# A change to a kernel

A Trainium2 kernel in raw Bass. Each change is traced through the code before it is run; then its result is given, and at the end why.

## The inputs

From the reference program:

~~~python
kernel_name = 'mk_xattn_ffn_d2_seqx_r8_5f6793'
~~~

The reference program's inputs, by name, type and shape:

~~~text
x: float32 [2, 256, 512]
ctx_4096: float32 [2, 512, 512]
mask_BxSxS2_ff0: float32 [2, 256, 512]
L0_xattn_x1_scale: float32 [1]
L0_xattn_x1_zp: float32 [1]
L0_xattn_x2_scale: float32 [1]
L0_xattn_x2_zp: float32 [1]
L0_ffn_w_gate: float32 [1376, 512]
L0_ffn_w_up: float32 [1376, 512]
L0_ffn_w_down: float32 [512, 1376]
L1_xattn_wq: float32 [512, 4096]
L1_xattn_wk: float32 [512, 1024]
L1_xattn_wv: float32 [512, 1024]
L1_xattn_wo: float32 [4096, 512]
L1_ffn_gate_w: float32 [1376, 512]
L1_ffn_up_w: float32 [1376, 512]
L1_ffn_down_w: float32 [512, 1376]
L1_ffn_gate_scale: float32 []
L1_ffn_up_scale: float32 []
L1_ffn_down_scale: float32 []
~~~

## The kernel

This version passes the check below. Parts that the changes do not touch are left out, as marked.

~~~python
from contextlib import ExitStack
import numpy as np
import concourse.bass as bass
from concourse import mybir
ALU = mybir.AluOpType
ACT = mybir.ActivationFunctionType
AX = mybir.AxisListType
F32 = mybir.dt.float32
F32R = mybir.dt.float32r
BF16 = mybir.dt.bfloat16
FP8 = mybir.dt.float8e4
U32 = mybir.dt.uint32
U16 = mybir.dt.uint16
I32 = mybir.dt.int32
P = 128
BATCH, SEQ, D, CTX = 2, 256, 512, 512
TOK = BATCH * SEQ
NT = TOK // P
KD = D // P
CTOK = BATCH * CTX
NCT = CTOK // P
NH, NKV, DH = 32, 8, 128
INTER = 1376
NI = -(-INTER // P)
IPAD = NI * P
BLK = 32
NMX = 3 * NI
MXT = 4
NFULL = NMX // MXT
NCH = NFULL + 1
CH = MXT * D
ROW_BANKS = ([4, 5, 0, 1], [4, 5, 6, 7])
L0_AT = 4
EXP_MASK = 0x7F800000
ROUND = 1.5 * 2.0 ** 23
LIFT = 2.0 ** 22
FLOOR = 1.5 * 2.0 ** 20
HALF = 2 * D
NSLOT = 4
NUNIT = NH * BATCH // 2
NTILE = 4
BIG = 3.0e38
class Tally:
    def __init__(self, sem):
        self.sem, self.n = sem, 0
    def mark(self, instruction):
        instruction.then_inc(self.sem, 1)
        self.n += 1
def after(eng, sem, value):
    if isinstance(value, int) and value <= 0:
        return
    eng.wait_ge(sem, value)
def first_keys(g):
    return isinstance(g, int) and g == 0
def within(index, count):
    return not isinstance(index, int) or 0 <= index < count
def build(nc, x, ctx_rows, ctx_cols, mask, scalars, ident, rope_k, rope_q, mxw, mxw_last,
          wk, wv, wq, wo, gate_w, up_w, down_w, k_scr, v_scr, out):
    with ExitStack() as ctx:
        def sem(name):
            return ctx.enter_context(nc.semaphore(name))
        def sb(name, shape, dt, scope=ctx):
            return scope.enter_context(nc.sbuf_tensor(name, shape, dt))
        ps = ctx.enter_context(nc.psum_tensor("ps", [P, 8 * 512], F32))
        psb = ps[:].bitcast(BF16)
        def bank(n, cols=512):
            return ps[:, n * 512:n * 512 + cols]
        def query_bank(head):
            return bank(7 if isinstance(head, int) and head == 1 else 6)
        def bank16(n, cols):
            return psb[:, n * 1024:n * 1024 + cols]
        X = sb("X", [P, NT, D], F32)
        xhat = sb("xhat", [P, NT, D], F32)
# ... lines 74 to 83 left out
        with ExitStack() as a:
# ... lines 85 to 97 left out
            WT = sb("WT", [P, NMX, D], BF16, a)
# ... lines 99 to 198 left out
        def _(sp):
            def mx_load(i):
                after(sp, mx_free, 2 * (i - 1))
                if i == NFULL:
                    sp.dma_start(mx_raw[:, i % 2, 0:D], mxw_last).then_inc(mx_in[i % 2], 16)
                else:
                    sp.dma_start(mx_raw[:, i % 2], mxw[i]).then_inc(mx_in[i % 2], 16)
            def k_load(i):
                after(sp, k_sums, 2 * (i - 1))
                sp.dma_start(wk_sb[:, i % 2], wk[i]).then_inc(wk_in[i % 2], 16)
            def kv_store(i):
                for n in range(2):
                    sp.wait_ge(k_roped, 2 * i + n + 1)
                    slot = (2 * i + n) % NSLOT
                    sp.dma_start(k_scr[i, n], k_cos[:, slot]).then_inc(k_stored[slot], 16)
                for n in range(2):
                    sp.wait_ge(v_copied, 2 * i + n + 1)
                    slot = (2 * i + n) % NSLOT
                    sp.dma_start(v_scr[4 * n:4 * n + 4, :, i].rearrange("g p c -> p g c"),
                                 v_st[:, slot].rearrange("p (g c) -> p g c", g=4)).then_inc(v_stored[slot], 16)
# ... lines 219 to 242 left out
            def wq_load(h, par):
                if within(h, NH):
                    after(sp, wq_split, h - 1)
                    sp.dma_start(wq_raw[:, par], wq[bass.ds(h, 1)].rearrange("o p k c -> (o p) k c")).then_inc(wq_in[par], 16)
            def wo_load(h, par):
                if within(h, NH):
                    after(sp, wo_split, h - 1)
                    sp.dma_start(wo_raw[:, par], wo[bass.ds(h, 1)].rearrange("o p c -> (o p) c")).then_inc(wo_in[par], 16)
            def keys_load(g, b):
                if within(g, NKV):
                    after(sp, k_split, 2 * (g - 1) + b + 1)
                    sp.dma_start(kr[:, b], k_scr[bass.ds(g, 1), b].rearrange("o p c -> (o p) c")).then_inc(kr_in[b], 16)
            def values_load(g, b):
                if within(g, NKV):
                    after(sp, v_split, 2 * (g - 1) + b + 1)
                    sp.dma_start(vr[:, b], v_scr[bass.ds(g, 1), :, 4 * b:4 * b + 4].rearrange("o p t c -> (o p) t c")).then_inc(vr_in[b], 16)
            def unit(U, u, g):
                wq_load(U + 4, u % 2)
                wo_load(U, u % 2)
                if u == 1:
                    keys_load(g + 1, 0)
                if u == 2:
                    keys_load(g + 1, 1)
                    values_load(g + 1, 0)
                if u == 3:
                    values_load(g + 1, 1)
# ... lines 269 to 285 left out
            def ffn_load(c, p):
                if within(c, NI):
                    after(sp, fw_split, 2 * c - 2)
                    for m, w in enumerate((gate_w, up_w, down_w)):
                        sp.dma_start(ffn_raw[:, p, m], w[bass.ds(c, 1)].rearrange("o p c -> (o p) c")).then_inc(fw_in[p], 16)
# ... lines 291 to 303 left out
        def _(pe):
            mm = nc.tensor.matmul
            def turn_quantised():
                for t in range(NT):
                    for k in range(KD):
                        last = nc.tensor.transpose(bank16(6, 2048).rearrange("p (k c) -> p k c", k=KD)[:, k, t * P:(t + 1) * P],
                                                   q1[:, t, k * P:(k + 1) * P], idb[:])
                last.then_inc(q1_turned, 1)
            def attention0(b):
                pe.wait_ge(q2_ready, b + 1)
                if b == 0:
                    pe.wait_ge(k_roped, 2 * L0_AT)
                else:
                    pe.wait_ge(l0_done, 2)
                for t in range(2):
# ... lines 319 to 324 left out
            def mx_turn(i):
                pe.wait_ge(mx_ready, i + 1)
                for h in range(1 if i == NFULL else 2):
                    after(pe, mx_kept, 2 * (i - 1) + h + 1)
                    for t in range(1 if i == NFULL else 2):
                        for k in range(KD):
                            lo = t * D + k * P
                            last = nc.tensor.transpose(bank16(h, HALF)[:, lo:lo + P],
                                                       mx_w[:, i % 2, h * HALF + lo:h * HALF + lo + P], idb[:])
                    last.then_inc(mx_turned, 1)
            def keys(i):
                pe.wait_ge(wk_in[i % 2], 16 * (i // 2 + 1))
                for b in range(2):
                    if i == 0:
                        pe.wait_ge(ctxT_in[b], 16)
                    after(pe, k_roped, 2 * (i - 1) + b + 1)
                    for k in range(KD):
                        last = mm(bank(4 + b), wk_sb[:, i % 2, k], ctxT[:, k, b * CTX:(b + 1) * CTX], start=(k == 0), stop=(k == KD - 1))
                    last.then_inc(k_sums, 1)
            def values(i):
                for n in range(2):
                    if i == 0:
                        pe.wait_ge(wv_in[n], 16)
                    after(pe, v_copied, 2 * (i - 1) + n + 1)
                    for k in range(KD):
                        last = mm(bank(6 + n), ctxT[:, k, i * P:(i + 1) * P], wv_sb[:, k, n * 512:(n + 1) * 512], start=(k == 0), stop=(k == KD - 1))
                    last.then_inc(v_sums, 1)
# ... lines 352 to 377 left out
            def gate_up(t):
                for c, (lo, hi) in enumerate(slices):
                    n = 3 * t + c
                    after(pe, inter_ready, n - 1)
                    w = (hi - lo) * P
                    for m in range(2):
                        for k in range(KD):
                            last = mm(bank(4 + 2 * (n % 2) + m, w).rearrange("p (t c) -> p t c", c=P), q1T[:, k, t * P:(t + 1) * P],
                                      WT[:, m * NI + lo:m * NI + hi, k * P:(k + 1) * P], start=(k == 0), stop=(k == KD - 1))
                    last.then_inc(gu_sums, 1)
            def turn_inter(t):
                pe.wait_ge(intq_ready, t + 1)
                after(pe, intT_ready, t)
                for c in range(NI):
                    last = nc.tensor.transpose(bank16(0, IPAD)[:, c * P:(c + 1) * P], int_q[:, t % 2, c * P:(c + 1) * P], idb[:])
                last.then_inc(intq_turned, 1)
            def down(t):
                pe.wait_ge(intT_ready, t + 1)
                after(pe, ffn0_done, t - 1)
                for c in range(NI):
                    last = mm(bank(2 + t % 2), int_T[:, t % 2, c * P:(c + 1) * P], WT[:, 2 * NI + c], start=(c == 0), stop=(c == NI - 1))
                last.then_inc(down_sums, 1)
# ... lines 400 to 412 left out
            def turn_rows(turn, banks):
                for t in range(NT):
                    pe.wait_ge(ln_ready, 4 * turn + t + 1)
                    for k in range(KD):
                        last = nc.tensor.transpose(bank(banks[k])[:, t * P:(t + 1) * P], xhat[:, t, k * P:(k + 1) * P], idf[:])
                        if t == NT - 1:
                            last.then_inc(xh_turned, 1)
            def three(out_ap, left, right, first, final):
                mm(out_ap, left[0], right[0], start=first, stop=False)
                mm(out_ap, left[0], right[1], start=False, stop=False)
                return mm(out_ap, left[1], right[0], start=False, stop=final)
            turn_rows(2, ROW_BANKS[0])
            def score(U, u, j, g):
                if not within(U, NUNIT):
                    return
                b, n, pair, hh = u % 2, 4 * U + j, (u // 2) % 2, j // 2
                if u < 2 and j == 0:
                    pe.wait_ge(k_split, 2 * g + b + 1)
                if b == 0 and j % 2 == 0:
                    pe.wait_ge(q_split, U + hh + 1)
                after(pe, exps, n - 1)
                cols = slice(b * SEQ + (j % 2) * P, b * SEQ + (j % 2) * P + P)
                three(bank(j % 2), [qt[:, pair, hh, s, cols] for s in range(2)], [kt[:, s, b] for s in range(2)],
                      True, True).then_inc(scores, 1)
            def turn_probs(U, u, j):
                V, v, i = (U, u, j - 3) if j == 3 else (U - 1, (u - 1) % 4, j + 1)
                if not within(V, NUNIT):
                    return
                n = 4 * V + i
                pe.wait_ge(probs, n + 1)
                after(pe, p_split, n - 1)
                for k in range(4):
                    last = nc.tensor.transpose(bank(2 + i % 2)[:, k * P:(k + 1) * P], prob[:, i, k * P:(k + 1) * P], idf[:])
                last.then_inc(p_turned, 1)
            def weigh(U, u, j, g):
                V, v, k = (U - 1, (u - 1) % 4, 0) if j == 3 else (U - 2, (u - 2) % 4, j + 1)
                if not within(V, NUNIT):
                    return
                b = v % 2
                if k == 0:
                    pe.wait_ge(p_split, 4 * V + 4)
                    after(pe, o_split, V - 1)
                    if v < 2:
                        pe.wait_ge(v_split, 2 * (g if u > 0 else g - 1) + b + 1)
                last = three(bank(4 + v % 2), [vt[:, s, b, k] for s in range(2)], [pT[:, v % 2, s, k] for s in range(2)],
                             k == 0, k == 3)
                if k == 3:
                    last.then_inc(pv_sums, 1)
            def query(U, u, j):
                H, par = U + 3, (u + 1) % 2
                if not within(H, NH) or j == 0:
                    return
                if j == 1:
                    pe.wait_ge(wq_split, H + 1)
                    first = isinstance(H, int) and H <= 2
                    after(pe, q_cosed, H // 2 if first else H)
                steps = [(k, l, r) for k in range(KD) for l, r in ((0, 0), (0, 1), (1, 0))]
                for n in range(4 * j - 4, 4 * j):
                    k, l, r = steps[n]
                    if isinstance(H, int) and H == 0 and (l, r) == (0, 0):
                        pe.wait_ge(xtl_ready, k + 1)
                    last = mm(query_bank(H), wq_sb[:, par, l, k], xt[:, r, k], start=(n == 0), stop=(n == 11))
                if j == 3:
                    last.then_inc(q_sums, 1)
            def project(U, u, j):
                V, v = U - 3, (u - 3) % 4
                if not within(V, NUNIT):
                    return
                i, hh, pair = j // 2, j % 2, (v // 2) % 2
                if j == 0:
                    pe.wait_ge(o_split, V + 1)
                    if v % 2 == 0:
                        pe.wait_ge(wo_split, V + 2)
                if hh == 0:
                    after(pe, proj_added, 2 * V + i)
                last = three(bank(7), [oT[:, v % 2, s, hh * SEQ + i * P:hh * SEQ + (i + 1) * P] for s in range(2)],
                             [wo_sb[:, pair, hh, s] for s in range(2)], hh == 0, hh == 1)
                if hh == 1:
                    last.then_inc(proj_sums, 1)
            def unit(U, u, g):
                for j in range(4):
                    if j % 2 == 1:
                        project(U, u, j)
                    score(U, u, j, g)
                    turn_probs(U, u, j)
                    weigh(U, u, j, g)
                    query(U, u, j)
                    if j % 2 == 0:
                        project(U, u, j)
            for U in range(-3, 4):
                unit(U, U % 4, U // 4)
            with pe.Fori(1, NKV - 1) as g:
                for u in range(4):
                    unit(4 * g + u, u, g)
            for U in range(NUNIT - 4, NUNIT + 3):
                unit(U, U % 4, U // 4)
            pe.wait_ge(proj_added, 2 * NUNIT)
            turn_rows(3, ROW_BANKS[1])
            def gate_up1(c, p):
                pe.wait_ge(fw_split, 2 * c + 1)
                after(pe, int1_ready, c - 1)
                for m, done in ((0, g1_sums), (1, u1_sums)):
                    for k in range(KD):
                        if isinstance(c, int) and c == 0 and m == 0:
                            pe.wait_ge(xtl_ready, KD + k + 1)
                        last = three(bank(2 * m + p), [fw[:, p, m, s, k * P:(k + 1) * P] for s in range(2)],
                                     [xt_again[:, s, k] for s in range(2)], k == 0, k == KD - 1)
                    last.then_inc(done, 1)
            def down1(c, p):
                pe.wait_ge(fw_split, 2 * c + 2)
                pe.wait_ge(int1_split, c + 1)
                for t in range(NT):
                    last = three(bank(4 + t), [int1s[:, p, s, t * P:(t + 1) * P] for s in range(2)],
                                 [fw[:, p, 2, s] for s in range(2)], isinstance(c, int) and c == 0, isinstance(c, int) and c == NI - 1)
                    last.then_inc(d1_sums, 1)
            gate_up1(0, 0)
            gate_up1(1, 1)
            down1(0, 0)
            with pe.Fori(1, (NI - 1) // 2) as it:
                gate_up1(2 * it, 0)
                down1(2 * it - 1, 1)
                gate_up1(2 * it + 1, 1)
                down1(2 * it, 0)
            gate_up1(NI - 1, 0)
            down1(NI - 2, 1)
            down1(NI - 1, 0)
        @block.scalar
        def _(act):
            copy = nc.scalar.copy
            def keep_quantised(turn):
                act.wait_ge(q1_turned, turn + 1)
                copy(q1T[:].rearrange("p k c -> p (k c)"), bank16(6, 2048)).then_inc(q1T_ready, 1)
            def swap(i):
                for b in range(2):
                    act.wait_ge(k_sums, 2 * i + b + 1)
                    after(act, k_roped, 2 * (i - 1) + b + 1)
                    copy(k_swp[0:64, b], ps[64:128, (4 + b) * 512:(5 + b) * 512])
                    copy(k_swp[64:128, b], ps[0:64, (4 + b) * 512:(5 + b) * 512]).then_inc(k_swapped, 1)
            def copy_values(i):
                for n in range(2):
                    act.wait_ge(v_sums, 2 * i + n + 1)
                    slot = (2 * i + n) % NSLOT
                    after(act, v_stored[slot], 16 * (i // 2))
                    copy(v_st[:, slot], bank(6 + n)).then_inc(v_copied, 1)
            def mx_keep(i):
                for h in range(1 if i == NFULL else 2):
                    n = 1 if i == NFULL else 2
                    act.wait_ge(mx_turned, 2 * i + h + 1)
                    copy(WT[:, MXT * i + 2 * h:MXT * i + 2 * h + n].rearrange("p t c -> p (t c)"), bank16(h, n * D)).then_inc(mx_kept, 1)
            def mx_lift(i, h):
                n = D if i == NFULL else HALF
                act.wait_ge(mx_scaled, i + 1)
                after(act, mx_free, 2 * i + h)
                nc.scalar.activation(ps[:, 1024:1024 + n], mx_raw[:, i % 2, h * HALF:h * HALF + n], ACT.Abs, scale=LIFT).then_inc(mx_lifted, 1)
            def context_scale(b):
                rows = ctx_f[:, 4 * b:4 * b + 4].rearrange("p t d -> p (t d)")
                if b == 0:
                    act.wait_ge(ctx_in, 16)
                    act.wait_ge(scal_step, 8)
                nc.scalar.activation(rows, rows, ACT.Identity, bias=sc[:, 3:4], scale=sx[:, 1:2]).then_inc(q2_scaled, 1)
                act.wait_ge(q2_scaled, b + 1)
                nc.scalar.activation(rows, rows, ACT.Identity, bias=sx[:, 6:7]).then_inc(q2_rounded, 1)
            def context_keep(b):
                act.wait_ge(q2_clipped, b + 1)
                nc.scalar.activation(q2[:, 4 * b:4 * b + 4].rearrange("p t d -> p (t d)"), ctx_f[:, 4 * b:4 * b + 4].rearrange("p t d -> p (t d)"),
                                     ACT.Identity, bias=sx[:, 7:8]).then_inc(q2_ready, 1)
            swap(0)
            mx_lift(0, 0)
            for i in range(NFULL):
# ... lines 582 to 586 left out
                    mx_keep(i - 1)
                if i + 1 < NFULL:
                    swap(i + 1)
                else:
                    keep_quantised(1)
                mx_lift(i + 1, 0)
                if i == 0:
                    context_scale(0)
                if i == 1:
                    context_keep(0)
                    context_scale(1)
                if i == 2:
                    context_keep(1)
            widths = [512, 512, 384]
            def silu(t):
                for c, w in enumerate(widths):
                    n = 3 * t + c
                    act.wait_ge(gu_sums, n + 1)
                    after(act, inter_ready, n - 1)
                    nc.scalar.activation(silu0[:, n % 2, 0:w], bank(4 + 2 * (n % 2), w), ACT.Silu).then_inc(silu_ready, 1)
            def keep_inter(t):
                act.wait_ge(intq_turned, t + 1)
                after(act, down_sums, t - 1)
                copy(int_T[:, t % 2], bank16(0, IPAD)).then_inc(intT_ready, 1)
            silu(0)
            mx_keep(NFULL - 1)
            silu(1)
            mx_keep(NFULL)
            keep_inter(0)
            for t in range(2, NT):
                silu(t)
                keep_inter(t - 1)
            keep_inter(NT - 1)
            def rows_high(turn, dst):
                for k in range(KD):
                    act.wait_ge(xh_turned, 4 * turn + k + 1)
                    copy(dst[:, 0, k], bank(ROW_BANKS[turn][k])).then_inc(xth_ready, 1)
            act.wait_ge(kr_in[0], 16)
            copy(kt[:, 0, 0], kr[:, 0]).then_inc(kh_ready, 1)
            act.wait_ge(kr_in[1], 16)
            copy(kt[:, 0, 1], kr[:, 1]).then_inc(kh_ready, 1)
            nc.scalar.activation(rsum[:, 0:1], sc[:, 0:1], ACT.Exp, scale=0.0)
            rows_high(0, xt)
            def exponent(U, u, j):
                if not within(U, NUNIT):
                    return
                n = 4 * U + j
                act.wait_ge(rowmax, n + 1)
                after(act, p_turned, n - 3)
                after(act, probs, n - 3)
                nc.scalar.activation(prob[:, j], bank(j % 2), ACT.Exp, bias=nmax[:, j:j + 1], scale=-1.0,
                                     accum_out=rsum[:, j:j + 1]).then_inc(exps, 1)
            def probs_high(U, u, j):
                V, v, i = (U, u, j - 3) if j == 3 else (U - 1, (u - 1) % 4, j + 1)
                if not within(V, NUNIT):
                    return
                n = 4 * V + i
                act.wait_ge(p_turned, n + 1)
                if i == 0:
                    after(act, pv_sums, V - 1)
                copy(pT[:, v % 2, 0, :, i * P:(i + 1) * P], bank(2 + i % 2).rearrange("p (k c) -> p k c", k=4)).then_inc(ph_ready, 1)
            def unit(U, u, g):
                for j in range(4):
                    if j == 0 and within(U + 2, NH):
                        H = U + 2
                        act.wait_ge(q_sums, H + 1)
                        after(act, q_roped, H)
                        copy(q_swp[0:64], query_bank(H)[64:128])
                        copy(q_swp[64:128], query_bank(H)[0:64]).then_inc(q_swapped, 1)
                    if j == 3 and within(U - 2, NUNIT):
                        V = U - 2
                        act.wait_ge(pv_sums, V + 1)
                        after(act, proj_sums, 2 * V - 2)
                        copy(oT[:, u % 2, 0], bank(4 + u % 2)).then_inc(oh_ready, 1)
                    probs_high(U, u, j)
                    exponent(U, u, j)
                    if j == 2 and within(U + 2, NH):
                        H, par = U + 2, (u + 2) % 4
                        act.wait_ge(q_roped, H + 1)
                        after(act, scores, 4 * U - 4 if u % 2 == 0 else 4 * U)
                        copy(qt[:, par // 2, par % 2, 0], q_cos[:]).then_inc(qh_ready, 1)
                    if j == 1 and u == 3 and not first_keys(g + 1) and within(g + 1, NKV):
                        act.wait_ge(kr_in[0], 16 * (g + 2))
                        after(act, scores, 4 * U)
                        copy(kt[:, 0, 0], kr[:, 0]).then_inc(kh_ready, 1)
                    if j == 1 and u == 0 and not first_keys(g) and within(g, NKV):
                        act.wait_ge(kr_in[1], 16 * (g + 1))
                        after(act, scores, 4 * U)
                        copy(kt[:, 0, 1], kr[:, 1]).then_inc(kh_ready, 1)
                    if j == 3 and u < 2 and within(g, NKV):
                        act.wait_ge(vr_in[u], 16 * (g + 1))
                        after(act, pv_sums, U - 1)
                        copy(vt[:, 0, u], vr[:, u]).then_inc(vh_ready, 1)
            for U in range(-3, 4):
                unit(U, U % 4, U // 4)
            with act.Fori(1, NKV - 1) as g:
                for u in range(4):
                    unit(4 * g + u, u, g)
            for U in range(NUNIT - 4, NUNIT + 3):
                unit(U, U % 4, U // 4)
            def silu_slice(c, p):
                act.wait_ge(g1_sums, c + 1)
                after(act, int1_ready, c - 1)
                nc.scalar.activation(silu1[:, p], bank(p), ACT.Silu, scale=sc[:, 4:5]).then_inc(silu1_ready, 1)
            def inter_high(c, p):
                act.wait_ge(int1_ready, c + 1)
                after(act, u1_sums, c + 1)
                copy(int1s[:, p, 0], int1[:, p]).then_inc(int1h_ready, 1)
            rows_high(1, xt_again)
            silu_slice(0, 0)
            inter_high(0, 0)
            with act.Fori(1, (NI + 1) // 2) as it:
                silu_slice(2 * it - 1, 1)
                inter_high(2 * it - 1, 1)
                silu_slice(2 * it, 0)
                inter_high(2 * it, 0)
        @block.gpsimd
        def _(pool):
            tt = nc.gpsimd.tensor_tensor
            blocks = lambda ap: ap.rearrange("p (n b) -> p n b", b=BLK)
            over = lambda ap, n: ap.unsqueeze(2).to_broadcast([P, n, BLK])
            nc.gpsimd.memset(ones[:], 1.0).then_inc(consts_ready, 1)
            def width(i):
                return D if i == NFULL else CH
            def scale_in(i):
                pool.wait_ge(mx_scale, i + 1)
                n, p = width(i), i % 2
                tt(blocks(mx_raw[:, p, 0:n]), blocks(mx_raw[:, p, 0:n]), over(mx_r[:, p, 0:n // BLK], n // BLK), ALU.mult).then_inc(mx_scaled, 1)
            def scale_out(i):
                pool.wait_ge(mx_rounded, i + 1)
                after(pool, mx_turned, 2 * (i - 1))
                n, p = width(i), i % 2
                tt(blocks(mx_w[:, p, 0:n]), blocks(mx_q[:, p, 0:n]), over(mx_e[:, p, 0:n // BLK], n // BLK), ALU.mult).then_inc(mx_ready, 1)
            def fp6_out(dst, n, turn, done):
                pool.wait_ge(f6_clipped, turn + 1)
                tt(blocks(dst), blocks(f6c[:, 0:n]), over(f6_e[:, 0:n // BLK], n // BLK), ALU.mult).then_inc(done, 1)
            def key_sine(i):
                for b in range(2):
                    pool.wait_ge(k_swapped, 2 * i + b + 1)
                    tt(k_swp[:, b], k_swp[:, b], ropeK[:, 1], ALU.mult).then_inc(k_sined, 1)
            scale_in(0)
            pool.wait_ge(rk_in, 16)
            for i in range(NFULL):
                key_sine(i)
                scale_in(i + 1)
                scale_out(i)
                if i == L0_AT + 1:
                    fp6_out(q1[:].rearrange("p t d -> p (t d)"), NT * D, 0, q1_ready)
            scale_out(NFULL)
            for t in range(NT):
                after(pool, intq_turned, t - 1)
                fp6_out(int_q[:, t % 2], IPAD, t + 1, intq_ready)
            def split(high, low, raw, h_done, l_done, count):
                pool.sem_inc(pool_past_wait, 1)
                nc.gpsimd.tensor_scalar(high, raw, 1.0, 1.0, ALU.mult, ALU.mult).then_inc(h_done, 1)
                pool.wait_ge(h_done, count)
                tt(low, raw, high.bitcast(F32), ALU.subtract).then_inc(l_done, 1)
            def unit(U, u, g):
                for j in range(4):
                    V, v, i = (U, u, j - 1) if j else (U - 1, (u - 1) % 4, 3)
                    if within(V, NUNIT):
                        pool.wait_ge(inverse, 4 * V + i + 1)
                        pool.sem_inc(pool_past_wait, 1)
                        nc.gpsimd.tensor_scalar(prob[:, i], prob[:, i], rinv[:, i:i + 1], 1.0, ALU.mult, ALU.mult).then_inc(probs, 1)
                    if j == 0 and within(U + 2, NH):
                        pool.wait_ge(q_swapped, U + 3)
                        tt(q_swp[:].rearrange("p (b c) -> p b c", b=BATCH), q_swp[:].rearrange("p (b c) -> p b c", b=BATCH),
                           ropeQ[:, 1].unsqueeze(1).to_broadcast([P, BATCH, SEQ]), ALU.mult).then_inc(q_sined, 1)
                    if j == 1 and within(U + 4, NH):
                        H, par = U + 4, u
                        load = g * 2 + (u + 4) // 2 + 1
                        pool.wait_ge(wq_in[par % 2], 16 * load)
                        after(pool, q_sums, H - 1)
                        split(wq_sb[:, par % 2, 0], wq_sb[:, par % 2, 1], wq_raw[:, par % 2], wqh_ready, wq_split, H + 1)
                    if j == 2 and within(U - 1, NH):
                        H, par = U - 1, (u - 1) % 4
                        load = g * 2 + (u + 3) // 2 - 1
                        pool.wait_ge(wo_in[par % 2], 16 * load)
                        if u % 2 == 1:
                            after(pool, proj_sums, 2 * U - 6)
                        split(wo_sb[:, par // 2, par % 2, 0], wo_sb[:, par // 2, par % 2, 1], wo_raw[:, par % 2], woh_ready, wo_split, H + 1)
            pool.wait_ge(wq_in[0], 16)
            split(wq_sb[:, 0, 0], wq_sb[:, 0, 1], wq_raw[:, 0], wqh_ready, wq_split, 1)
            pool.wait_ge(rq_in, 16)
            for U in range(-3, 4):
                unit(U, U % 4, U // 4)
            with pool.Fori(1, NKV - 1) as g:
                for u in range(4):
                    unit(4 * g + u, u, g)
            for U in range(NUNIT - 4, NUNIT + 3):
                unit(U, U % 4, U // 4)
            def split_gate_up(c, p, turn):
                pool.wait_ge(fw_in[p], 48 * (turn + 1))
                after(pool, u1_sums, c - 1)
                pool.sem_inc(pool_past_wait, 1)
                for m in range(2):
                    nc.gpsimd.tensor_scalar(fw[:, p, m, 0], ffn_raw[:, p, m], 1.0, 1.0, ALU.mult, ALU.mult).then_inc(fwh_ready, 1)
                pool.wait_ge(fwh_ready, 3 * c + 2)
                tt(fw[:, p, 0:2, 1], ffn_raw[:, p, 0:2], fw[:, p, 0:2, 0].bitcast(F32), ALU.subtract).then_inc(fw_split, 1)
            def split_down(c, p):
                after(pool, d1_sums, NT * (c - 1))
                pool.sem_inc(pool_past_wait, 1)
                nc.gpsimd.tensor_scalar(fw[:, p, 2, 0], ffn_raw[:, p, 2], 1.0, 1.0, ALU.mult, ALU.mult).then_inc(fwh_ready, 1)
                pool.wait_ge(fwh_ready, 3 * c + 3)
                tt(fw[:, p, 2, 1], ffn_raw[:, p, 2], fw[:, p, 2, 0].bitcast(F32), ALU.subtract).then_inc(fw_split, 1)
            pool.wait_ge(pv_sums, NUNIT)
            split_gate_up(0, 0, 0)
            split_down(0, 0)
            split_gate_up(1, 1, 0)
            split_down(1, 1)
            with pool.Fori(1, (NI - 1) // 2) as it:
                for j in range(2):
                    split_gate_up(2 * it + j, j, it)
                    split_down(2 * it + j, j)
            split_gate_up(NI - 1, 0, (NI - 1) // 2)
            split_down(NI - 1, 0)
        @block.vector
        def _(dve):
            tt, ts, stt = nc.vector.tensor_tensor, nc.vector.tensor_scalar, nc.vector.scalar_tensor_tensor
            blocks = lambda ap: ap.rearrange("p (n b) -> p n b", b=BLK)
            over = lambda ap, n: ap.unsqueeze(2).to_broadcast([P, n, BLK])
            ln, scal, quant, f6s = Tally(ln_step), Tally(scal_step), Tally(quant_step), Tally(f6_step)
            def chain(tally, instruction):
                tally.mark(instruction)
                dve.wait_ge(tally.sem, tally.n)
            def row_stats(t):
                ln.mark(nc.vector.bn_stats(stats[:, t], X[:, t]))
            def normalise(lo, hi):
                dve.wait_ge(ln_step, ln.n)
                for t in range(lo, hi):
                    ln.mark(nc.vector.bn_aggr(meanvar[:, t], stats[:, t]))
# ... lines 818 to 827 left out
            def layernorm():
                for t in range(NT):
                    row_stats(t)
                normalise(0, NT)
            def rows(ap):
                return ap.rearrange("p t d -> p (t d)")
            def fake_quant(dst, src, inv, zero, done):
                chain(quant, ts(src, src, inv, zero, ALU.mult, ALU.add))
                chain(quant, ts(src, src, 0.0, 255.0, ALU.max, ALU.min))
                ts(dst, src, ROUND, ROUND + 128.0, ALU.add, ALU.subtract).then_inc(done, 1)
# ... lines 838 to 852 left out
            def clip_context(b):
                dve.wait_ge(q2_rounded, b + 1)
                rows_b = rows(ctx_f[:, 4 * b:4 * b + 4])
                ts(rows_b, rows_b, ROUND, ROUND + 255.0, ALU.max, ALU.min).then_inc(q2_clipped, 1)
            def sum_rows():
                dve.wait_ge(q1_ready, 1)
                chain(quant, nc.vector.tensor_reduce(rs1[:, 0], q1[:], AX.X, ALU.add))
                chain(quant, ts(rs1[:, 1], rs1[:, 0], sx[:, 3:4], None, ALU.mult))
            def attention0(b):
                dve.wait_ge(l0_sums, b + 1)
                chain(quant, ts(col[:], bank(6 + b), sx[:, 5:6], sx[:, 2:3], ALU.add, ALU.mult))
                for t in range(2 * b, 2 * b + 2):
                    quant.mark(stt(xhat[:, t], bank(4 + t % 2), rs1[:, 1, t:t + 1], col[:], ALU.add, ALU.add))
                dve.wait_ge(quant_step, quant.n)
                for t in range(2 * b, 2 * b + 2):
                    stt(X[:, t], xhat[:, t], sx[:, 4:5], X[:, t], ALU.mult, ALU.add).then_inc(l0_done, 1)
            def width(i):
                return D if i == NFULL else CH
            def mx_exponents(i):
                p, n = i % 2, width(i)
                m = n // BLK
                dve.wait_ge(mx_in[p], 16 * (i // 2 + 1))
                after(dve, mx_ready, i - 1)
                nc.vector.tensor_reduce(mx_amax[:, 0:m], blocks(mx_raw[:, p, 0:n]), AX.X, ALU.max, apply_absolute_value=True).then_inc(mxa_step, 1)
                dve.wait_ge(mxa_step, 2 * i + 1)
                ts(mx_e[:, p, 0:m].bitcast(U32), mx_amax[:, 0:m].bitcast(U32), EXP_MASK, 0x80000000, ALU.bitwise_and, ALU.bitwise_or).then_inc(mxa_step, 1)
                dve.wait_ge(mxa_step, 2 * i + 2)
                ts(mx_r[:, p, 0:m].bitcast(I32), mx_e[:, p, 0:m].bitcast(I32), -1.0, -(2.0 ** 24), ALU.mult, ALU.add).then_inc(mx_scale, 1)
            def mx_round(i, h):
                p, n = i % 2, D if i == NFULL else HALF
                v = mx_raw[:, p, h * HALF:h * HALF + n]
                lifted = psb[:, 2048:2048 + 2 * n].rearrange("p (n h) -> p n h", h=2)[:, :, 1]
                dve.wait_ge(mx_lifted, 2 * i + h + 1)
                stt(v, lifted, FLOOR, v, ALU.max, ALU.add).then_inc(mx_added, 1)
                dve.wait_ge(mx_added, 2 * i + h + 1)
                stt(mx_q[:, p, h * HALF:h * HALF + n], lifted, FLOOR, v, ALU.max, ALU.subtract).then_inc(mx_free, 1)
            def mx_clip(i):
                p, n = i % 2, width(i)
                dve.wait_ge(mx_free, 2 * i + (1 if i == NFULL else 2))
                ts(mx_q[:, p, 0:n], mx_q[:, p, 0:n], 1.5, -1.5, ALU.min, ALU.max).then_inc(mx_rounded, 1)
            def key_cosine(i):
                for b in range(2):
                    dve.wait_ge(k_swapped, 2 * i + b + 1)
                    tt(bank(4 + b), bank(4 + b), ropeK[:, 0], ALU.mult).then_inc(k_cosed, 1)
            def key_rotate(i, b):
                slot = (2 * i + b) % NSLOT
                dve.wait_ge(k_cosed, 2 * i + b + 1)
                dve.wait_ge(k_sined, 2 * i + b + 1)
                after(dve, k_stored[slot], 16 * (i // 2))
                tt(k_cos[:, slot], bank(4 + b), k_swp[:, b], ALU.add).then_inc(k_roped, 1)
            def fp6(src, n):
                m = n // BLK
                chain(f6s, nc.vector.tensor_reduce(f6_amax[:, 0:m], blocks(src), AX.X, ALU.max, apply_absolute_value=True))
                chain(f6s, ts(f6_amax[:, 0:m], f6_amax[:, 0:m], 2.0 ** -100, None, ALU.max))
                chain(f6s, ts(f6_amax[:, 0:m].bitcast(U32), f6_amax[:, 0:m].bitcast(U32), EXP_MASK, None, ALU.bitwise_and))
                chain(f6s, ts(f6_r[:, 0:m].bitcast(I32), f6_amax[:, 0:m].bitcast(I32), -1.0, float(0x7F000000), ALU.mult, ALU.add))
                chain(f6s, ts(f6_r[:, 0:m], f6_r[:, 0:m], 2.0 ** -4, None, ALU.mult))
                chain(f6s, tt(blocks(f6[:, 0:n]), blocks(src), over(f6_r[:, 0:m], m), ALU.mult, saturate=False))
            def fp6_clip(n, earlier):
                m = n // BLK
                for s, count in earlier:
                    after(dve, s, count)
                ts(f6_e[:, 0:m], f6_amax[:, 0:m], 2.0 ** 4, None, ALU.mult)
                ts(f6c[:, 0:n], f6[:, 0:n], 7.5 / 64, -7.5 / 64, ALU.min, ALU.max).then_inc(f6_clipped, 1)
# ... lines 917 to 923 left out
                mx_exponents(i + 1)
                key_rotate(i, 0)
                mx_round(i, 1)
                key_rotate(i, 1)
                mx_clip(i)
                if i == 1:
                    clip_context(0)
                    sum_rows()
                if i == 2:
                    clip_context(1)
                if i == L0_AT - 1:
                    attention0(0)
                    attention0(1)
                    dve.wait_ge(l0_done, NT)
                if i == L0_AT:
                    layernorm()
                if i == L0_AT + 1:
                    dve.wait_ge(ln_ready, 2 * NT)
                    fp6(rows(xhat[:]), NT * D)
                    fp6_clip(NT * D, [])
            mx_round(NFULL, 0)
            mx_clip(NFULL)
            bounds = [(0, 512), (512, 1024), (1024, IPAD)]
            def inter_products(t):
                for c, (lo, hi) in enumerate(bounds):
                    n = 3 * t + c
                    dve.wait_ge(silu_ready, n + 1)
                    tt(int0[:, lo:hi], silu0[:, n % 2, 0:hi - lo], bank(5 + 2 * (n % 2), hi - lo), ALU.mult).then_inc(inter_ready, 1)
            def inter_quantise(t):
                dve.wait_ge(inter_ready, 3 * t + 3)
                fp6(int0[:], IPAD)
                fp6_clip(IPAD, [(q1_ready, 2), (intq_ready, t)])
            def add_down(t):
                dve.wait_ge(down_sums, t + 1)
                tt(X[:, t], bank(2 + t % 2), X[:, t], ALU.add).then_inc(ffn0_done, 1)
            inter_products(0)
            inter_quantise(0)
            inter_products(1)
            inter_quantise(1)
            for t in range(2, NT):
                inter_products(t)
                inter_quantise(t)
                add_down(t - 2)
            add_down(NT - 2)
            dve.wait_ge(ffn0_done, NT - 1)
            for t in range(NT - 1):
                row_stats(t)
            normalise(0, NT - 1)
            add_down(NT - 1)
            dve.wait_ge(ffn0_done, NT)
            row_stats(NT - 1)
            normalise(NT - 1, NT)
            def rows_low(turn, dst):
                for k in range(KD):
                    dve.wait_ge(xth_ready, 4 * turn + k + 1)
                    tt(dst[:, 1, k], bank(ROW_BANKS[turn][k]), dst[:, 0, k].bitcast(F32), ALU.subtract).then_inc(xtl_ready, 1)
            rows_low(0, xt)
            for b in range(BATCH):
                dve.wait_ge(kh_ready, b + 1)
                tt(kt[:, 1, b], kr[:, b], kt[:, 0, b].bitcast(F32), ALU.subtract).then_inc(k_split, 1)
            dve.wait_ge(mask_in, 16)
            def unit(U, u, g):
                for j in range(4):
                    if j % 2 == 1 and within(U - 3, NUNIT):
                        V, v, i = U - 3, (u - 3) % 4, j // 2
                        dve.wait_ge(proj_sums, 2 * V + i + 1)
                        tile = 2 * (v % 2) + i
                        tt(X[:, tile], bank(7), X[:, tile], ALU.add).then_inc(proj_added, 1)
                        if isinstance(U, int) and U == NUNIT + 2 and i == 0:
                            dve.wait_ge(proj_added, 2 * NUNIT - 1)
                            for t in range(NT - 1):
                                row_stats(t)
                    if j == 3 and within(U - 2, NUNIT):
                        dve.wait_ge(oh_ready, U - 1)
                        tt(oT[:, u % 2, 1], bank(4 + u % 2), oT[:, u % 2, 0].bitcast(F32), ALU.subtract).then_inc(o_split, 1)
                    if within(U, NUNIT):
                        n = 4 * U + j
                        dve.wait_ge(scores, n + 1)
                        dve.sem_inc(dve_past_wait, 1)
                        nc.vector.tensor_tensor_reduce(out=bank(j % 2), in0=bank(j % 2), in1=mask_sb[:, 2 * (u % 2) + j % 2],
                                                       scale=-1.0, scalar=BIG, op0=ALU.add, op1=ALU.min,
                                                       accum_out=nmax[:, j:j + 1]).then_inc(rowmax, 1)
                    V, v, i = (U, u, j - 1) if j else (U - 1, (u - 1) % 4, 3)
                    if within(V, NUNIT):
                        dve.wait_ge(exps, 4 * V + i + 1)
                        nc.vector.reciprocal(rinv[:, i:i + 1], rsum[:, i:i + 1]).then_inc(inverse, 1)
                    if j == 0 and within(U + 2, NH):
                        H = U + 2
                        if isinstance(U, int) and H == 0:
                            dve.wait_ge(rq_in, 16)
                        dve.wait_ge(q_swapped, H + 1)
                        after(dve, q_split, H)
                        tt(q_cos[:].rearrange("p (b c) -> p b c", b=BATCH), query_bank(H).rearrange("p (b c) -> p b c", b=BATCH),
                           ropeQ[:, 0].unsqueeze(1).to_broadcast([P, BATCH, SEQ]), ALU.mult).then_inc(q_cosed, 1)
                    V, v, i = (U, u, j - 3) if j == 3 else (U - 1, (u - 1) % 4, j + 1)
                    if within(V, NUNIT):
                        dve.wait_ge(ph_ready, 4 * V + i + 1)
                        tt(pT[:, v % 2, 1, :, i * P:(i + 1) * P], bank(2 + i % 2).rearrange("p (k c) -> p k c", k=4),
                           pT[:, v % 2, 0, :, i * P:(i + 1) * P].bitcast(F32), ALU.subtract).then_inc(p_split, 1)
                    if j == 1 and within(U + 2, NH):
                        dve.wait_ge(q_sined, U + 3)
                        dve.wait_ge(q_cosed, U + 3)
                        tt(q_cos[:], q_cos[:], q_swp[:], ALU.add).then_inc(q_roped, 1)
                    if j == 2 and within(U + 2, NH):
                        par = (u + 2) % 4
                        dve.wait_ge(qh_ready, U + 3)
                        tt(qt[:, par // 2, par % 2, 1], q_cos[:], qt[:, par // 2, par % 2, 0].bitcast(F32), ALU.subtract).then_inc(q_split, 1)
                    if j == 2 and u in (3, 0) and not first_keys(g + 1 if u == 3 else g) and within(g + 1 if u == 3 else g, NKV):
                        b = 0 if u == 3 else 1
                        dve.wait_ge(kh_ready, 2 * (g + 1) + 1 if u == 3 else 2 * g + 2)
                        tt(kt[:, 1, b], kr[:, b], kt[:, 0, b].bitcast(F32), ALU.subtract).then_inc(k_split, 1)
                    if j == 0 and u in (1, 2) and within(g, NKV):
                        b = u - 1
                        dve.wait_ge(vh_ready, 2 * g + b + 1)
                        tt(vt[:, 1, b], vr[:, b], vt[:, 0, b].bitcast(F32), ALU.subtract).then_inc(v_split, 1)
            for U in range(-3, 4):
                unit(U, U % 4, U // 4)
            with dve.Fori(1, NKV - 1) as g:
                for u in range(4):
                    unit(4 * g + u, u, g)
            for U in range(NUNIT - 4, NUNIT + 3):
                unit(U, U % 4, U // 4)
            def inter1(c, p):
                dve.wait_ge(silu1_ready, c + 1)
                dve.wait_ge(u1_sums, c + 1)
                stt(int1[:, p], bank(2 + p), sc[:, 5:6], silu1[:, p], ALU.mult, ALU.mult).then_inc(int1_ready, 1)
                dve.wait_ge(int1h_ready, c + 1)
                tt(int1s[:, p, 1], int1[:, p], int1s[:, p, 0].bitcast(F32), ALU.subtract).then_inc(int1_split, 1)
            dve.wait_ge(proj_added, 2 * NUNIT)
            row_stats(NT - 1)
            normalise(0, NT)
            rows_low(1, xt_again)
            inter1(0, 0)
            with dve.Fori(1, (NI + 1) // 2) as it:
                inter1(2 * it - 1, 1)
                inter1(2 * it, 0)
            for t in range(NT):
                dve.wait_ge(d1_sums, NT * (NI - 1) + t + 1)
                stt(res[:, t], bank(4 + t), sc[:, 6:7], X[:, t], ALU.mult, ALU.add).then_inc(res_ready, 1)
def rope_tables(length, factor):
    inv = (1.0 / 10000.0 ** (np.arange(0, DH, 2, dtype=np.float32) / DH)).astype(np.float32)
    angle = np.arange(length, dtype=np.float32)[None, :] * inv[:, None]
    cos, sin = np.cos(angle), np.sin(angle)
    table = np.stack([np.concatenate([cos, cos]), np.concatenate([-sin, sin])], axis=1)
    return np.ascontiguousarray((table * factor).astype(np.float32))
def kernel(x, ctx_4096, mask_BxSxS2_ff0, L0_xattn_x1_scale, L0_xattn_x1_zp, L0_xattn_x2_scale, L0_xattn_x2_zp,
           L0_ffn_w_gate, L0_ffn_w_up, L0_ffn_w_down, L1_xattn_wq, L1_xattn_wk, L1_xattn_wv, L1_xattn_wo,
           L1_ffn_gate_w, L1_ffn_up_w, L1_ffn_down_w, L1_ffn_gate_scale, L1_ffn_up_scale, L1_ffn_down_scale):
    import concourse.bacc as bacc
    from concourse.bass_utils import run_bass_kernel_spmd
    arr = np.asarray
    def pad(w, rows):
        return np.concatenate([w, np.zeros((rows - w.shape[0], w.shape[1]), w.dtype)])
    def slices(w):
        k, n = w.shape
        return w.reshape(k // P, P, n // P, P).transpose(2, 1, 0, 3)
    ctx2 = arr(ctx_4096).reshape(CTOK, D)
    gate, up = pad(arr(L0_ffn_w_gate), IPAD), pad(arr(L0_ffn_w_up), IPAD)
    down = pad(arr(L0_ffn_w_down).T, IPAD).T
    down = down.reshape(KD, P, NI, P).transpose(2, 1, 0, 3).reshape(IPAD, D)
    tiles = np.concatenate([gate, up, down]).reshape(NMX, P, D)
    chunks = tiles[:NFULL * MXT].reshape(NFULL, MXT, P, D).transpose(0, 2, 1, 3).reshape(NFULL, P, CH)
    scalars = np.concatenate([arr(v).reshape(1) for v in (
        L0_xattn_x1_scale, L0_xattn_x1_zp, L0_xattn_x2_scale, L0_xattn_x2_zp,
        L1_ffn_gate_scale, L1_ffn_up_scale, L1_ffn_down_scale, L1_ffn_down_scale)])
    arrays = {
# ... lines 1090 to 1101 left out
        "wq": slices(arr(L1_xattn_wq)),
        "wo": arr(L1_xattn_wo).reshape(NH, DH, D),
        "gate_w": slices(pad(arr(L1_ffn_gate_w), IPAD).T).reshape(NI, P, D),
        "up_w": slices(pad(arr(L1_ffn_up_w), IPAD).T).reshape(NI, P, D),
# ... lines 1106 to 1109 left out
    args = [nc.dram_tensor(k, v.shape, mybir.dt.from_np(v.dtype), kind="ExternalInput").ap() for k, v in arrays.items()]
    k_scr = nc.dram_tensor("k_scr", (NKV, BATCH, P, CTX), F32, kind="Internal").ap()
    v_scr = nc.dram_tensor("v_scr", (NKV, P, NCT, DH), F32, kind="Internal").ap()
    out = nc.dram_tensor("out", (TOK, D), F32, kind="ExternalOutput").ap()
    build(nc, *args, k_scr, v_scr, out)
    result = run_bass_kernel_spmd(nc, [arrays], core_ids=[0])
    return result.results[0]["out"].reshape(BATCH, SEQ, D)
~~~

## The check

Each version is built for the chip and then run in the instruction-level simulator with its race detector on. The run must end, and the outputs must be finite and agree with the reference within bounds. A version can fail by a data race, a semaphore race, a deadlock, NaN or inf, wrong values, a read of memory that it has not written, or a refusal by the build. The simulator fills memory that was never written with NaN and refuses most reads of bytes that still belong to an earlier tile.

## Change 1, to the kernel above

~~~diff
--- before.py
+++ after.py
@@ -489,14 +489,20 @@
                              [wo_sb[:, pair, hh, s] for s in range(2)], hh == 0, hh == 1)
                 if hh == 1:
                     last.then_inc(proj_sums, 1)
+            def first(U):
+                return isinstance(U, int) and U == 0
             def unit(U, u, g):
                 for j in range(4):
                     if j % 2 == 1:
                         project(U, u, j)
                     score(U, u, j, g)
+                    if first(U) and j < 2:
+                        for part in range(3 * j // 2 + 1, 2 * j + 2):
+                            query(-1, 3, part)
                     turn_probs(U, u, j)
                     weigh(U, u, j, g)
-                    query(U, u, j)
+                    if not isinstance(U, int) or U != -1:
+                        query(U, u, j)
                     if j % 2 == 0:
                         project(U, u, j)
             for U in range(-3, 4):
@@ -646,8 +652,9 @@
                     after(act, pv_sums, V - 1)
                 copy(pT[:, v % 2, 0, :, i * P:(i + 1) * P], bank(2 + i % 2).rearrange("p (k c) -> p k c", k=4)).then_inc(ph_ready, 1)
             def unit(U, u, g):
+                late = isinstance(U, int) and U == 0
                 for j in range(4):
-                    if j == 0 and within(U + 2, NH):
+                    if j == (2 if late else 0) and within(U + 2, NH):
                         H = U + 2
                         act.wait_ge(q_sums, H + 1)
                         after(act, q_roped, H)
@@ -660,7 +667,7 @@
                         copy(oT[:, u % 2, 0], bank(4 + u % 2)).then_inc(oh_ready, 1)
                     probs_high(U, u, j)
                     exponent(U, u, j)
-                    if j == 2 and within(U + 2, NH):
+                    if j == (3 if late else 2) and within(U + 2, NH):
                         H, par = U + 2, (u + 2) % 4
                         act.wait_ge(q_roped, H + 1)
                         after(act, scores, 4 * U - 4 if u % 2 == 0 else 4 * U)
@@ -742,17 +749,18 @@
                 pool.wait_ge(h_done, count)
                 tt(low, raw, high.bitcast(F32), ALU.subtract).then_inc(l_done, 1)
             def unit(U, u, g):
+                late = isinstance(U, int) and U == 0
                 for j in range(4):
                     V, v, i = (U, u, j - 1) if j else (U - 1, (u - 1) % 4, 3)
                     if within(V, NUNIT):
                         pool.wait_ge(inverse, 4 * V + i + 1)
                         pool.sem_inc(pool_past_wait, 1)
                         nc.gpsimd.tensor_scalar(prob[:, i], prob[:, i], rinv[:, i:i + 1], 1.0, ALU.mult, ALU.mult).then_inc(probs, 1)
-                    if j == 0 and within(U + 2, NH):
+                    if j == (2 if late else 0) and within(U + 2, NH):
                         pool.wait_ge(q_swapped, U + 3)
                         tt(q_swp[:].rearrange("p (b c) -> p b c", b=BATCH), q_swp[:].rearrange("p (b c) -> p b c", b=BATCH),
                            ropeQ[:, 1].unsqueeze(1).to_broadcast([P, BATCH, SEQ]), ALU.mult).then_inc(q_sined, 1)
-                    if j == 1 and within(U + 4, NH):
+                    if j == (2 if late else 1) and within(U + 4, NH):
                         H, par = U + 4, u
                         load = g * 2 + (u + 4) // 2 + 1
                         pool.wait_ge(wq_in[par % 2], 16 * load)
@@ -983,6 +991,7 @@
                 tt(kt[:, 1, b], kr[:, b], kt[:, 0, b].bitcast(F32), ALU.subtract).then_inc(k_split, 1)
             dve.wait_ge(mask_in, 16)
             def unit(U, u, g):
+                late = isinstance(U, int) and U == 0
                 for j in range(4):
                     if j % 2 == 1 and within(U - 3, NUNIT):
                         V, v, i = U - 3, (u - 3) % 4, j // 2
@@ -1007,7 +1016,7 @@
                     if within(V, NUNIT):
                         dve.wait_ge(exps, 4 * V + i + 1)
                         nc.vector.reciprocal(rinv[:, i:i + 1], rsum[:, i:i + 1]).then_inc(inverse, 1)
-                    if j == 0 and within(U + 2, NH):
+                    if j == (2 if late else 0) and within(U + 2, NH):
                         H = U + 2
                         if isinstance(U, int) and H == 0:
                             dve.wait_ge(rq_in, 16)
@@ -1020,11 +1029,11 @@
                         dve.wait_ge(ph_ready, 4 * V + i + 1)
                         tt(pT[:, v % 2, 1, :, i * P:(i + 1) * P], bank(2 + i % 2).rearrange("p (k c) -> p k c", k=4),
                            pT[:, v % 2, 0, :, i * P:(i + 1) * P].bitcast(F32), ALU.subtract).then_inc(p_split, 1)
-                    if j == 1 and within(U + 2, NH):
+                    if j == (2 if late else 1) and within(U + 2, NH):
                         dve.wait_ge(q_sined, U + 3)
                         dve.wait_ge(q_cosed, U + 3)
                         tt(q_cos[:], q_cos[:], q_swp[:], ALU.add).then_inc(q_roped, 1)
-                    if j == 2 and within(U + 2, NH):
+                    if j == (3 if late else 2) and within(U + 2, NH):
                         par = (u + 2) % 4
                         dve.wait_ge(qh_ready, U + 3)
                         tt(qt[:, par // 2, par % 2, 1], q_cos[:], qt[:, par // 2, par % 2, 0].bitcast(F32), ALU.subtract).then_inc(q_split, 1)
~~~

### Trace

1. Hunks in the diff's order.
   - PE: adds `first(U)`. In unit 0, `query(-1, 3, part)` runs after `score` for j = 0 and 1, and the ordinary query call is skipped in unit -1. It touches `wq_sb[:, 0]`, `xt`, PSUM bank 6, `wq_split`, `q_cosed` and `q_sums`.
   - Scalar: in unit 0, the swap into `q_swp` moves from j=0 to j=2 (`q_sums`, `q_swapped`).
   - Scalar: in unit 0, the `qt[..., 0]` copy moves from j=2 to j=3 (`q_roped`, `qh_ready`).
   - GpSimd: in unit 0, the sine moves from j=0 to j=2 and the `wq` split of head 4 from j=1 to j=2 (`q_sined`, `wqh_ready`, `wq_split`).
   - Vector: in unit 0, the cosine moves from j=0 to j=2, the add from j=1 to j=2, and the low split from j=2 to j=3 (`q_cosed`, `q_roped`, `q_split`).

2. Are all parts of head 2's query issued once? With j=0, `range(3 * j // 2 + 1, 2 * j + 2)` is range(1, 2), which gives part 1. With j=1 it is range(2, 4), which gives parts 2 and 3. In `query(-1, 3, part)`, H = 2 and par = (3+1)%2 = 0. Part p issues steps 4p-4 to 4p-1, so the twelve matmuls run in order with `start=(n == 0)` and `stop=(n == 11)`. The third part gives the single `q_sums` increment, making 3. The skipped unit -1 call would have issued the same head, so nothing is doubled or lost. The name `first` inside `query` is a local boolean and does not disturb the new function.

3. Are head 2's operands and bank available in unit 0? Part 1 waits `wq_split` >= 3. GpSimd splits H = U+4 = 2 in unit -2 at j=1, after `q_sums` >= 1, which PE gives in unit -3. This closes. `after(pe, q_cosed, H // 2 if first else H)` waits for 1, head 0's cosine. `query_bank(2)` and `query_bank(0)` are both bank 6. Head 0's cosine runs in Vector unit -2 at j=0, after `dve.wait_ge(q_swapped, H + 1)`, so both readers of head 0's bank 6 have finished. Head 1 sits in bank 7. No bank conflict appears.

4. Do PE's own scores reach this point? `score(0,0,0)` waits `k_split` >= 1 and `q_split` >= 1. Vector makes the first key splits before its units and head 0's `q_split` in unit -2 at j=2. Then `scores` becomes 1 and part 1 runs. In j=1, `score(0,0,1)` has `after(pe, exps, 0)`, which is no wait, and raises `scores` to 2. Parts 2 and 3 then raise `q_sums` to 3. `turn_probs` and `weigh` return for negative V in j=0 and j=1 of unit 0.

5. What follows on PE in unit 0, j=1? U is 0, so the new guard lets `query(U, u, j)` through as `query(0, 0, 1)`. There H = 3 and par = 1. It waits `wq_split` >= 4: head 3 is split in GpSimd unit -1 at j=1, after `q_sums` >= 2, and heads 0 and 1 were summed in PE units -3 and -2. That wait is satisfied. Next, `first = isinstance(H, int) and H <= 2` is false, so the wait is `q_cosed` >= 3. Heads 0 and 1 account for 2, so the third increment must be head 2's cosine.

6. When does Vector issue head 2's cosine? It is `if j == (2 if late else 0) and within(U + 2, NH)`, with late true in unit 0, hence j=2. Vector's j=2 body begins with the block under `if within(U, NUNIT)`: n = 4*0+2 = 2 and `dve.wait_ge(scores, n + 1)`, that is `scores` >= 3. The cosine is below that wait in the same instruction stream, so it cannot pass it.

7. Who makes `scores` 3? Only `three(...).then_inc(scores, 1)` inside `score`, once per call. Units -3 to -1 return from `within(U, NUNIT)`. The calls for unit 0, j=0 and j=1 give 2. The third is `score(0, 0, 2)` at PE j=2, after `query(0, 0, 1)` in PE's program. PE is held at `q_cosed` >= 3, which requires Vector past `scores` >= 3, which requires PE past `q_cosed` >= 3.

   Could another increment break this? `q_cosed` is raised only in that cosine block, once per head. The cycle therefore does not depend on timing.

8. Would the earlier placement have avoided it? With the cosine at j=0, Vector needs only `scores` >= 1, `q_swapped` >= 3 and `q_split` >= 2, its own from unit -1, before it. Head 2's sums existed from unit -1. PE at j=1 then finds `q_cosed` at 3 without needing its own j=2 score. The move past the j=2 score wait creates the cycle; PE's remaining wait was left in j=1.

9. Do the other engines get caught or fail earlier?
   - Scalar unit 0: j=0 and j=1 do exponents 0 and 1 after `rowmax` 1 and 2. At j=2 the swap waits `q_sums` >= 3, which is met, so the swap runs and `q_swapped` becomes 3. It reads bank 6 after head 2's matmuls and writes `q_swp` after `q_roped` >= 2. PE writes nothing more to bank 6, since it is blocked. Scalar then stops at `rowmax` >= 3 in `exponent`.
   - GpSimd at j=2: it first normalises i=1 after `inverse` >= 2, the reciprocal Vector issues at its own j=2 below the `scores` wait. So `inverse` stays at 1 and GpSimd also stops.
   - Vector at j=1: it gives row maximum 2 and the first reciprocal, then stops at j=2.
   - No unordered pair is seen in these prefixes: the swap's bank 6 read is ordered by `q_sums`, and the `wq_sb` slot 0 rewrite waits `q_sums` >= 3 in code that is never reached.

10. The moved work has sound operands and banks up to the block. The certain fault is the circular wait at unit 0: PE on `q_cosed` 3 in j=1 against Vector on `scores` 3 in j=2. It is met on every schedule before any later slot reuse matters. Lines left out lie outside these unit bodies and cannot supply the missing increments between them. The forecast is a deadlock.

Verdict before the run: it deadlocks (chance of passing: 2 in 100).

### Result

The version deadlocked.

~~~text
DeadlockException: Deadlock detected!
simulate(): machine quiescent with 20 timeline(s) still parked — deadlock:
  core 0 I-1045: parked on SemWait { wait: SyncWait { sync_type: semaphore, id: 186, ant_name: Some("q_cosed"), wait_mode: sem_ge_imm, wait_value: Some(3), wait_reg: None }, receive_overhead_ns: 29 }
  core 0 I-185: parked on SemWait { wait: SyncWait { sync_type: semaphore, id: 178, ant_name: Some("wq_split"), wait_mode: sem_ge_imm, wait_value: Some(5), wait_reg: None }, receive_overhead_ns: 0 }
  core 0 I-2652: parked on SemWait { wait: SyncWait { sync_type: semaphore, id: 193, ant_name: Some("rowmax"), wait_mode: sem_ge_imm, wait_value: Some(3), wait_reg: None }, receive_overhead_ns: 8 }
[cut]
~~~

## Trying a fix

Step 7 found it: I-1045 on `q_cosed` 3 is PE's `query(0, 0, 1)`, and Scalar's `rowmax` 3 needs Vector past `scores` 3. Vector's cosine must precede its j=2 score wait; j=1 suffices and keeps the postponed query, swap and sine. The printed message is cut.

~~~diff
--- before.py
+++ after.py
@@ -1017,5 +1017,5 @@
                         dve.wait_ge(exps, 4 * V + i + 1)
                         nc.vector.reciprocal(rinv[:, i:i + 1], rsum[:, i:i + 1]).then_inc(inverse, 1)
-                    if j == (2 if late else 0) and within(U + 2, NH):
+                    if j == (1 if late else 0) and within(U + 2, NH):
                         H = U + 2
                         if isinstance(U, int) and H == 0:
~~~

Scalar's j=2 swap needs only `q_sums` 3, `q_roped` 2 (already met) and the exponent after `rowmax` 2, all reachable before Vector's j=1 cosine. That cosine then releases PE to issue score 3. The later sine, add and splits still have their producers first, and head 3 still waits before rewriting bank 6. No count or buffer changes. The remaining risk is an ordering or semaphore race in the postponed steps that the deadlock hid; the recounted waits show none. Chance of passing: 90 in 100.

The patched version passed the check.

The run confirms that the cycle is gone and that the postponed swap, sine, add and splits pass beside it; the patched version was not run on a chip. The patch cures the fault and gives up one slot of the cosine's delay. "Vector's cosine must precede its j=2 score wait" is too strong: PE could instead issue head 3's query parts after `score(0, 0, 2)`.

## Why change 1 failed

The rule is in-order issue on each engine together with the code's own waits: an instruction cannot satisfy a wait that stands before it in a circle of streams. Before the change the cosine stood at j=0, behind only the first of unit 0's score waits, and PE issues that score before head 3's query. The Trainium skill, in its guide to debugging hangs, names unsatisfiable semaphore waits as a cause, so a chip would hang too (not run).

The trace in hindsight. The forecast was right. Steps 5 to 7 decided it, and they hold: PE's wait, the cosine's place in Vector's stream and the count of the score increments. The message confirms PE's wait from step 5 and Scalar's from step 9. GpSimd's stop at `inverse` >= 2 and Vector's at `scores` >= 3 are not in its printed part, yet follow from the code. Step 7's count assumes that no left-out line raises `scores` or `q_cosed`; PE's printed stop at `q_cosed` 3 agrees with it. Step 8 places the fault in the cosine's move past the j=2 score wait, and the patched version passed with the cosine at j=1. Its account of j=0 holds for the unit as it was, with head 2's query and swap early. With the swap postponed, a cosine at j=0 would deadlock too: its `q_swapped` >= 3 comes from Scalar's j=2, behind `rowmax` >= 2, which Vector gives only at j=1.

To carry over. When a producer is moved to a later slot of a software-pipelined unit, list the waits it now stands behind on its own engine. Then follow each wait to the instruction that satisfies it, through every engine on the way, and check that none of these instructions stands behind a wait that only the moved producer, or an instruction after it in its stream, can meet.
